# A change to a kernel

A Trainium2 kernel in raw Bass. Each change is traced through the code before it is run; then its result is given, and at the end why.

## The inputs

From the reference program:

~~~python
kernel_name = 'mk_seq_preln_d1_jaxref_r8_d3a063'
~~~

The reference program's inputs, by name, type and shape:

~~~text
L0_attn_hidden_states: float32 [16, 256, 128]
L0_attn_attn_norm_w: float32 [128]
L0_attn_Wq: float32 [128, 64]
L0_attn_Wk: float32 [128, 64]
L0_attn_Wv: float32 [128, 128]
L0_attn_Wg: float32 [128, 128]
L0_attn_Wgk1: float32 [128, 16]
L0_attn_Wgk2: float32 [16, 64]
L0_attn_bgk2: float32 [64]
L0_attn_gnorm_w: float32 [32]
L0_attn_Wo: float32 [128, 128]
L0_attn_mlp_norm_w: float32 [128]
L0_attn_W_gate: float32 [128, 352]
L0_attn_W_up: float32 [128, 352]
L0_attn_W_down: float32 [352, 128]
L0_ffn_ew: float32 [6, 3]
L0_ffn_act_w: float32 [6]
L0_ffn_We: float32 [20, 128, 128]
L0_ffn_be: float32 [20, 128]
L0_ffn_Wq: float32 [6, 128, 128]
L0_ffn_Wk: float32 [6, 128, 128]
L0_ffn_Wv: float32 [6, 128, 128]
L0_ffn_Wo: float32 [6, 128, 128]
L0_ffn_ln_g: float32 [128]
L0_ffn_ln_b: float32 [128]
~~~

## The kernel

This version passes the check below. Parts that the changes do not touch are left out, as marked.

~~~python
from contextlib import ExitStack
import numpy as np
import concourse.bass as bass
from concourse import mybir
ALU = mybir.AluOpType
ACT = mybir.ActivationFunctionType
AX_X = mybir.AxisListType.X
F32 = mybir.dt.float32
F32R = mybir.dt.float32r
BF16 = mybir.dt.bfloat16
U32 = mybir.dt.uint32
P = 128
D = 128
BATCH, T = 16, 256
TILES = BATCH * T // P
LN_EPS, RMS_EPS, FFN_LN_EPS = 1e-5, 1e-6, 1e-6
GH, DK, DV, CHUNK = 4, 16, 32, 64
QK = GH * DK
GATE_NORM = 16.0
RANK = 16
MLP = 352
MT = 3
MROWS = [128, 128, MLP - 256]
TPI = 4
TOK = TPI * P
ITERS = TILES // TPI
BPI = TOK // T
NODES, MAX_PREV, EDGES = 6, 5, 20
H, DH = 8, 16
PAIRS = H // 2
KT = T // P
LIVE = 8
GROUPS = BATCH // LIVE
STEPS = NODES * LIVE * GROUPS
VW = 32
GCOL = 4
JH = H // 2
HALF = P // 2
PARTS = 3
KROWS = PARTS * DH
MROW = 3
MCOLS = 2 * MROW * JH
UNITS = 8
S_AT, M_AT, X_AT, D_AT, Z_AT, W_AT, V_AT = 2, 3, 4, 5, 6, 7, 8
FYS = 3
STACKS = 5
VALS = 3
FIRST_RING = (0, 1, 2)
RING = ((4, 5), (0, 1), (2, 6))
ORDER = (("x", 0), ("s", 0), ("s", 1), ("x", 1), ("x", 2), ("s", 2), ("x", 3), ("s", 3))
IN, OUT = 3, 7
EARLY = 3
TAILS = {8: ITERS - 2, 12: ITERS - 1}
K_HI, K_LO, Q_HI, Q_LO = range(4)
def graph():
    out, at = [], 0
    for c in range(NODES):
        n = min(c + 1, MAX_PREV)
        s = c - n
        out.append(dict(e=(at + n - 1, at, at + n // 2), src=(c - 1, s, s + n // 2)))
        at += n
    return out
GRAPH = graph()
LOGS = "natural_log_exp_and_others"
def mlp_bank(m, j):
    first = 4 if isinstance(j, int) and j == ITERS - 1 else 6
    return first + (0, 1, 0, 0, 1, 1, 0, 1)[m]
def fold_bank(c):
    return (3, 0, 3, 0, 3, 7)[c]
class Event:
    def __init__(self, sem, place, events):
        self.sem, self.place, self.events = sem, place, events
    def at(self, n):
        return n * self.events + self.place
C_ID, C_CUM, C_MASK, C_MEAN, C_HEAD, C_STATE, C_SIGN, C_END = 0, 128, 256, 768, 896, 900, 1028, 1029
def constants():
# ... lines 77 to 81 left out
    c[:, C_MASK:C_MASK + GH * P] = np.tile(causal, (1, GH))
# ... lines 83 to 88 left out
def build(nc, a, consts, out):
    ds = bass.ds
    with ExitStack() as ctx:
        def sb(name, shape, dt=F32):
            return ctx.enter_context(nc.sbuf_tensor(name, shape, dt))
        def sem(name):
            return ctx.enter_context(nc.semaphore(name))
        bank = [ctx.enter_context(nc.psum_tensor(f"bank{n}", [P, 512], F32)) for n in range(8)]
        def quads(n):
            return bank[n][:, :].rearrange("p (t d) -> p t d", t=4)
# ... lines 99 to 107 left out
        xall = sb("xall", [P, TILES, D])
# ... lines 109 to 115 left out
        eps_col = sb("eps_col", [P, 1])
# ... lines 117 to 123 left out
        lng = sb("lng", [P, 2, D])
# ... lines 125 to 136 left out
        UW = 22760
# ... lines 138 to 140 left out
            def carve(*dims, rows=P):
                n = int(np.prod(dims))
                v = region[0:rows, at[0]:at[0] + n]
                at[0] += n
                assert at[0] <= UW, at[0]
                if len(dims) == 2:
                    v = v.rearrange("p (a b) -> p a b", a=dims[0])
                elif len(dims) == 3:
                    v = v.rearrange("p (a b c) -> p a b c", a=dims[0], b=dims[1])
                return v
            return carve, at
        carve, used = carver()
# ... lines 153 to 170 left out
        sq = carve(TOK)
# ... lines 172 to 189 left out
        carve, used = carver()
# ... lines 191 to 202 left out
        carve, used = carver()
        probT = [carve(KT * H, T) for _ in range(2)]
        rec = carve(KT * H)
        ctxc = carve(T)
        ctxT = carve(T)
        fy = [carve(KT, D) for _ in range(FYS)]
        fyn = carve(KT, D)
        fst = carve(KT, 6)
        fag = carve(KT, 2)
        fmean = carve(KT)
        fr = carve(KT)
        frt = carve(3, KT)
        node = carve(LIVE, NODES - 1, T)
        used[0] = max(used[0], first_end)
        vaug = [carve(KT, H * VW) for _ in range(VALS)]
        mx = [carve(KT * 2 * JH) for _ in range(2)]
        mrest = carve(KT * 2 * JH)
        x1n = carve(TPI, D)
        st2 = carve(TPI, 6)
        mv2 = carve(TPI, 2)
        ve3 = carve(TPI)
        rr3 = carve(TPI)
        rt3 = carve(TPI)
        def names(text):
            return {n: sem(n) for n in text.split()}
        def chain(name, events):
            one, events = sem(name), events.split()
            return {e: Event(one, k + 1, len(events)) for k, e in enumerate(events)}
        L = names("x_first x_half x_in const_in wa_in gk_in wo_in mlp_in cols_in nodew_in wout_in scal_in ln_in")
        S = names("wa_ok we_t we_c fold_ps fold_ok be_c "
                  "bias_w wz_ok am0 pads_ok eps_ok one_ok ones_ok heads_ok scaled_ok prep_d")
        A = names("xn_ok h_ok hT_ps hT_ok z_ps b_ps eb_ok qkp_ps qke_ok qbd_ok "
# ... lines 235 to 237 left out
        B = names("qk_ps v_ps2 qk_ok hi_ok lo_ok vals_ok s_ps max_ok mhi_ok mrest_ok mmid_ok mlo_ok mt_ps mt_ok x_ps exp_ok pv_ok "
                  "node_ok vones off_ok out_ok out_stored last_stored")
        A.update(chain("ln1", "bn1 mv1 ve_ok rl ra rb rc rstd1_ok"))
        A.update(chain("rms2", "ve2_ok r2l r2a r2b r2c rstd2_ok"))
        A.update(chain("ln2", "bn2 mv2 ve3_ok r3l r3a r3b r3c rstd3_ok"))
        B.update(chain("fsum", "fin_read fbn fag_ok"))
        B.update(chain("fin", "frl fra frb frc frd fr_ok fnb_ok fyn_ok"))
        B.update(chain("fout", "fg_ok"))
        A.update(chain("logsig", "zb_ok za_ok e_ok l_ok gl_ok"))
        A.update(chain("state", "kvs_ok s2m_ok s2_ok s3m_ok s3_ok"))
        A.update(chain("outs", "o_ps o_ok"))
        A.update(chain("heads", "sq_ok ms_ps msl_ok rstd_ok u_ok at_ps x2_ok ss_ok"))
        S.update(chain("gk", "gk1_t gk1_c gk_ps"))
        S.update(chain("bias", "bias_ps bias_c bo_ps bo_ok bias_f nb_b nb_ps"))
        B.update(chain("ctx", "outT_ok rec_ok ctxc_ok ctxT_ok node_ps"))
        a_ps = [sem(f"a_ps{t}") for t in range(TPI)]
        stacked = [sem(f"stacked{r}") for r in range(STACKS)]
        m_in = [sem(f"m_in{n}") for n in range(2)]
        x_d = a["L0_attn_hidden_states"].rearrange("b t d -> (b t) d").rearrange("(n p) d -> p n d", p=P)
        out_d = out.rearrange("b t d -> (b t) d").rearrange("(n t p) d -> n p t d", t=KT, p=P)
        def col(v):
            return v.rearrange("(d a) -> d a", a=1)
        def slots(eng, body, prepare={}):
            for n in range(-1, 3):
                body(*(m if m >= 0 else None for m in (n + 1, n, n - 1, n - 2)))
                if n in prepare:
                    prepare[n]()
            with eng.Fori(3, ITERS - 1) as n:
                body(n + 1, n, n - 1, n - 2)
            for n in range(ITERS - 1, ITERS + 2):
                body(*(m if m < ITERS else None for m in (n + 1, n, n - 1, n - 2)))
                if n in prepare:
                    prepare[n]()
        class Step:
            def __init__(self, n):
                self.n = n
                self.c, self.lb = n % (NODES * LIVE) // LIVE, n % LIVE
                self.f = n // (NODES * LIVE) * LIVE + self.lb
                self.last = self.c == NODES - 1
            def nodes(self):
                whole, rest = divmod(self.n, NODES * LIVE)
                return whole * (NODES - 1) * LIVE + min(rest + 1, (NODES - 1) * LIVE)
            def uses(self, ring):
                return self.n // ring + 1
        def late(j):
            if j is None or isinstance(j, int) and (j == 0 or j == ITERS - 1):
                return None
            return j - 1
        def at_slot(t, behind):
            return Step(t - behind) if 0 <= t - behind < STEPS else None
        def node_slots(body):
            for t in range(EARLY, STEPS + W_AT):
                body(*stages(t))
        def stages(t):
            return (t, *(at_slot(t, n) for n in (0, S_AT, M_AT, X_AT, D_AT, Z_AT, W_AT, V_AT)))
        def place(t, kind, k):
            return t * len(ORDER) + ORDER.index((kind, k))
        def holder(p):
            for q in range(p - len(RING), EARLY * len(ORDER) - 1, -len(RING)):
                kind, k = ORDER[q % len(ORDER)]
                n = at_slot(q // len(ORDER), S_AT if kind == "s" else X_AT)
                if n is not None:
                    return kind, n.n * UNITS + 2 * k
            return None
        def s_bank(s, k, e):
            if s.n + S_AT < EARLY:
                return bank[FIRST_RING[(2 * k + e) % len(FIRST_RING)]]
            return bank[RING[place(s.n + S_AT, "s", k) % len(RING)][e]]
        def x_bank(x, k, e):
            return bank[RING[place(x.n + X_AT, "x", k) % len(RING)][e]]
        def unit(k):
            return k // 2, k % 2
        def update(bb, c):
            at = (bb * KT + c // 2) * D
            return bank[3][(c % 2) * QK:(c % 2) * QK + QK, at:at + D]
        def ends(bb, c):
            at = bb * T + (c + 1) * CHUNK - 1
            return eb[0:QK, at:at + 1]
        def decay(bb, c):
            at = bb * T + (c + 1) * CHUNK - 1
            return eb[:, at:at + 1]
        def final_root(eng, z):
            f = z.f
            eng.wait_ge(B["fra"].sem, B["fra"].at(f))
            eng.tensor_tensor(frt[:, 0, :], fr, fr, ALU.mult)
            eng.tensor_scalar(frt[:, 1, :], fr, 1.5, None, ALU.mult)
            eng.tensor_scalar(fmean, fag[:, :, 0], -1.0, None, ALU.mult)
            eng.tensor_scalar(frt[:, 2, :], fag[:, :, 1], FFN_LN_EPS, -0.5, ALU.add, ALU.mult).then_inc(B["frb"].sem, 1)
            eng.wait_ge(B["frb"].sem, B["frb"].at(f))
            eng.tensor_tensor(frt[:, 0, :], frt[:, 0, :], frt[:, 2, :], ALU.mult).then_inc(B["frc"].sem, 1)
            eng.wait_ge(B["frc"].sem, B["frc"].at(f))
            eng.tensor_tensor(frt[:, 0, :], frt[:, 0, :], fr, ALU.mult).then_inc(B["frd"].sem, 1)
            eng.wait_ge(B["frd"].sem, B["frd"].at(f))
            eng.tensor_tensor(fr, frt[:, 0, :], frt[:, 1, :], ALU.add).then_inc(B["fr_ok"].sem, 1)
            eng.wait_ge(B["fr_ok"].sem, B["fr_ok"].at(f))
            eng.tensor_tensor(fmean, fmean, fr, ALU.mult).then_inc(B["fnb_ok"].sem, 1)
        def final_scale(eng, w):
            f = w.f
            tiles = xall[:, ds(f * KT, KT), :]
            eng.wait_ge(B["fyn_ok"].sem, B["fyn_ok"].at(f))
            eng.tensor_tensor(fyn, fyn, lng[:, 0:1, :].to_broadcast([P, KT, D]), ALU.mult).then_inc(B["fg_ok"].sem, 1)
            eng.wait_ge(B["fg_ok"].sem, B["fg_ok"].at(f))
            eng.tensor_tensor(tiles, fyn, tiles, ALU.add).then_inc(B["out_ok"], 1)
        block = ctx.enter_context(nc.Block())
        @block.sync
        def _(sp):
            sp.dma_start(xall[:, 0:TPI, :], x_d[:, 0:TPI, :]).then_inc(L["x_first"], 16)
            sp.dma_start(cst[:, :], consts).then_inc(L["const_in"], 16)
            sp.dma_start(wa[:, 0:QK], a["L0_attn_Wq"]).then_inc(L["wa_in"], 16)
            sp.dma_start(wa[:, QK:2 * QK], a["L0_attn_Wk"]).then_inc(L["wa_in"], 16)
            sp.dma_start(wa[:, 2 * QK:2 * QK + D], a["L0_attn_Wv"]).then_inc(L["wa_in"], 16)
            sp.dma_start(wa[:, 2 * QK + D:], a["L0_attn_Wg"]).then_inc(L["wa_in"], 16)
            sp.dma_start(wo[:, :], a["L0_attn_Wo"]).then_inc(L["wo_in"], 16)
            sp.dma_start(wgu[:, 0, :], a["L0_attn_W_gate"]).then_inc(L["mlp_in"], 16)
            sp.dma_start(wgu[:, 1, :], a["L0_attn_W_up"]).then_inc(L["mlp_in"], 16)
            sp.dma_start(wd[:, 0:2, :], a["L0_attn_W_down"][0:256, :].rearrange("(m p) d -> p m d", p=P)).then_inc(L["mlp_in"], 16)
            sp.dma_start(wd[0:MROWS[2], 2, :], a["L0_attn_W_down"][256:MLP, :]).then_inc(L["mlp_in"], 16)
            sp.dma_start(xall[:, TPI:TILES // 2, :], x_d[:, TPI:TILES // 2, :]).then_inc(L["x_half"], 16)
            sp.dma_start(be_rows, a["L0_ffn_be"]).then_inc(L["nodew_in"], 16)
            sp.dma_start(we_raw, a["L0_ffn_We"].rearrange("e d n -> d e n")).then_inc(L["nodew_in"], 16)
            for j, w in enumerate(("Wq", "Wk", "Wv")):
                sp.dma_start(wqkv_raw[:, j, :, :], a["L0_ffn_" + w].rearrange("c d n -> d c n")).then_inc(L["nodew_in"], 16)
            sp.dma_start(wo_raw, a["L0_ffn_Wo"].rearrange("c d n -> d c n")).then_inc(L["nodew_in"], 16)
            sp.dma_start(xall[:, TILES // 2:, :], x_d[:, TILES // 2:, :]).then_inc(L["x_in"], 16)
            for h in range(H):
                at = VW * (h % GCOL) + DH * (h // GCOL)
                sp.dma_start(w_out[at:at + DH, :, :], a["L0_ffn_Wo"][:, DH * h:DH * h + DH, :].rearrange("c d n -> d c n")).then_inc(L["wout_in"], 16)
            def stack(a):
                r, old = a.n % STACKS, at_slot(a.n, STACKS)
                if old is not None:
                    sp.wait_ge(B["x_ps"], old.n * UNITS + UNITS)
                for blk, (k, q) in enumerate(((K_HI, Q_HI), (K_HI, Q_LO), (K_LO, Q_HI))):
                    if blk == 0:
                        sp.wait_ge(B["hi_ok"], a.n + 1)
                    if blk == 1:
                        sp.wait_ge(B["lo_ok"], a.n + 1)
                    for s in range(2):
                        to = HALF * s + DH * blk
                        sp.dma_start(st[r][to:to + DH, :, :].bitcast(F32),
                                     hl[a.n % 2][HALF * s:HALF * s + HALF, k:q + 1:q - k, :].bitcast(F32))\
                            .then_inc(stacked[r], 16)
            def maxima_rows(m):
                old = at_slot(m.n, 2)
                if old is not None:
                    sp.wait_ge(B["x_ps"], old.n * UNITS + UNITS)
                else:
                    sp.wait_ge(S["ones_ok"], 3)
                sp.wait_ge(B["mt_ok"], m.n + 1)
                for s in range(2):
                    of = s * MROW * JH
                    sp.dma_start(mst[m.n % 2][HALF * s:HALF * s + MROW, :, :], mrows[m.n % 2][of:of + MROW * JH, :]).then_inc(m_in[m.n % 2], 16)
            def phase(t, a, s, m, x, d, z, w, v):
                if m is not None:
                    maxima_rows(m)
                if a is not None:
                    stack(a)
            for t in range(EARLY):
                phase(*stages(t))
            node_slots(phase)
            sp.wait_ge(B["out_ok"], BATCH)
            sp.dma_start(out_d[BATCH - 1], xall[:, (BATCH - 1) * KT:BATCH * KT, :]).then_inc(B["last_stored"], 16)
            sp.wait_ge(B["last_stored"], 16)
        @block.gpsimd
        def _(pool):
            pool.memset(ones[:, :], 1.0).then_inc(S["ones_ok"], 1)
            for n in range(2):
                pool.memset(mst[n][:, :, :], 0.0).then_inc(S["ones_ok"], 1)
            pool.dma_start(scal[:, 0:18], a["L0_ffn_ew"].rearrange("a b -> (a b)").partition_broadcast(P)).then_inc(L["scal_in"], 16)
            pool.dma_start(scal[:, 18:24], a["L0_ffn_act_w"].partition_broadcast(P)).then_inc(L["scal_in"], 16)
            pool.dma_start(lng[:, 0, :], a["L0_ffn_ln_g"].partition_broadcast(P)).then_inc(L["ln_in"], 16)
            pool.dma_start(lng[:, 1, :], a["L0_ffn_ln_b"].partition_broadcast(P)).then_inc(L["ln_in"], 16)
            pool.memset(eps_col[:, :], RMS_EPS).then_inc(S["eps_ok"], 1)
            pool.memset(one_col[:, :], 1.0).then_inc(S["one_ok"], 1)
            pool.memset(qbd, 0.0).then_inc(S["pads_ok"], 1)
# ... lines 412 to 416 left out
            def first(f, i, k, j):
# ... lines 418 to 431 left out
                if k is not None:
                    tiles = xall[:, ds(TPI * k, TPI), :]
                    pool.tensor_tensor(tiles, x2, tiles, ALU.add).then_inc(A["res_ok"], 1)
                if i is not None:
                    for c, (got, scaled, did) in ((1, ("kvs_ok", "s2m_ok", "s2_ok")), (2, ("s2_ok", "s3m_ok", "s3_ok"))):
# ... lines 437 to 443 left out
            def split(a):
                to = hl[a.n % 2]
                old = at_slot(a.n, 2)
                if old is not None:
                    pool.wait_ge(stacked[old.n % STACKS], 96 * old.uses(STACKS))
                pool.wait_ge(B["qk_ok"], a.n + 1)
                pool.tensor_tensor(to[:, 0::2, :], qk[a.n % 2], one_col[:, :].unsqueeze(2).to_broadcast([P, 2, T]), ALU.mult)\
                    .then_inc(B["hi_ok"], 1)
                pool.wait_ge(B["hi_ok"], a.n + 1)
                pool.tensor_tensor(to[:, 1::2, :], qk[a.n % 2], to[:, 0::2, :].bitcast(F32), ALU.subtract)\
                    .then_inc(B["lo_ok"], 1)
            def last_offset(z):
                tiles = xall[:, ds(z.f * KT, KT), :]
                pool.wait_ge(A["xn2_ok"], ITERS)
                pool.tensor_tensor(tiles, tiles, lng[:, 1:2, :].to_broadcast([P, KT, D]), ALU.add).then_inc(B["off_ok"], 1)
            def split_maxima(m):
                old = at_slot(m.n, 2)
                if old is not None:
                    pool.wait_ge(B["mt_ps"], old.n + 1)
                pool.wait_ge(B["max_ok"], m.n * UNITS + UNITS)
                flat = mx[m.n % 2].rearrange("p (t s j) -> p t s j", t=KT, s=2)
                rest = mrest.rearrange("p (t s j) -> p t s j", t=KT, s=2)
                hi, mid, low = (mxp[m.n % 2][:, :, :, i, :] for i in range(MROW))
                one = one_col[:, :].unsqueeze(2).unsqueeze(3).to_broadcast([P, KT, 2, JH])
                pool.tensor_tensor(hi, flat, one, ALU.mult).then_inc(B["mhi_ok"], 1)
                pool.wait_ge(B["mhi_ok"], m.n + 1)
                pool.tensor_tensor(rest, flat, hi, ALU.subtract).then_inc(B["mrest_ok"], 1)
                pool.wait_ge(B["mrest_ok"], m.n + 1)
                pool.tensor_tensor(mid, rest, one, ALU.mult).then_inc(B["mmid_ok"], 1)
                pool.wait_ge(B["mmid_ok"], m.n + 1)
                pool.tensor_tensor(low, rest, mid, ALU.subtract).then_inc(B["mlo_ok"], 1)
# ... lines 475 to 487 left out
            def value_ones():
                pool.wait_ge(S["fold_ok"], NODES)
                pool.wait_ge(S["bias_ps"].sem, S["bias_ps"].at(0))
                for n in range(VALS):
                    v = vaug[n].rearrange("p k (h w) -> p k h w", w=VW)
                    pool.memset(v[:, :, :, DH + 1:], 0.0)
                    pool.memset(v[:, :, :, DH:DH + 1], 1.0).then_inc(B["vones"], 1)
            pool.wait_ge(S["one_ok"], 1)
            slots(pool, first, {0: stack_heads, ITERS - 1: value_ones})
            def phase(t, a, s, m, x, d, z, w, v):
                if m is not None:
                    split_maxima(m)
                if w is not None and w.last and w.n < STEPS - 1:
                    final_root(pool, w)
                if v is not None and v.last and v.n < STEPS - 1:
                    pool.wait_ge(B["off_ok"], v.f + 1)
                    final_scale(pool, v)
                if z is not None and z.c == 3:
                    last_offset(z)
                if a is not None:
                    split(a)
                if v is not None and v.last and v.n < STEPS - 1:
                    pool.wait_ge(B["out_ok"], v.f + 1)
                    pool.dma_start(out_d[v.f], xall[:, v.f * KT:v.f * KT + KT, :]).then_inc(B["out_stored"], 16)
            pool.wait_ge(L["ln_in"], 32)
            for t in range(1, EARLY):
                phase(*stages(t))
            node_slots(phase)
            pool.wait_ge(B["out_stored"], 16 * (BATCH - 1))
        @block.scalar
        def _(act):
            act.dma_start(wgk1, a["L0_attn_Wgk1"]).then_inc(L["gk_in"], 16)
            act.dma_start(wgk2, a["L0_attn_Wgk2"]).then_inc(L["gk_in"], 16)
            act.dma_start(cols[:, 0:1], col(a["L0_attn_attn_norm_w"])).then_inc(L["cols_in"], 16)
            act.dma_start(bgk[:, :], a["L0_attn_bgk2"].partition_broadcast(P)).then_inc(L["gk_in"], 16)
            act.dma_start(cols[:, 1:2], col(a["L0_attn_mlp_norm_w"])).then_inc(L["cols_in"], 16)
            for h in range(GH):
                act.dma_start(cols[DV * h:DV * h + DV, 2:3], col(a["L0_attn_gnorm_w"])).then_inc(L["cols_in"], 16)
            act.preload_act_table_set(LOGS)
            act.wait_ge(S["gk1_t"].sem, S["gk1_t"].at(0))
            act.activation(wgk1T, bank[6][0:RANK, 0:P], ACT.Copy).then_inc(S["gk1_c"].sem, 1)
            def first(f, i, k, j):
# ... lines 530 to 566 left out
                if i is not None:
                    act.wait_ge(A["g_ps"], i + 1)
                    act.activation(sg, bank[0][:, :], ACT.Tanh, scale=0.5).then_inc(A["eg_ok"], 1)
                if j is not None:
                    gate_tanh(j, 2)
# ... lines 572 to 597 left out
                if i is not None:
# ... lines 599 to 604 left out
                    act.wait_ge(A["ms_ps"].sem, A["ms_ps"].at(i))
                    act.activation(sq, bank[5][:, :], ACT.Ln, bias=eps_col[:, 0:1]).then_inc(A["msl_ok"].sem, 1)
                    act.wait_ge(A["msl_ok"].sem, A["msl_ok"].at(i))
                    act.activation(sq, sq, ACT.Exp, scale=-0.5).then_inc(A["rstd_ok"].sem, 1)
                if f is not None:
                    act.wait_ge(A["b_ps"], f + 1)
                    act.activation(eb, bank[1][:, :], ACT.Exp, scale=sign_col).then_inc(A["eb_ok"], 1)
                    act.wait_ge(A["v_ps"], f + 1)
                    act.activation(vsb, quads(4), ACT.Copy).then_inc(A["v_ok"], 1)
            def inverse_root(v, r, n, ready, log, done, sems=A, scale=1.0, bias=0.0):
                act.wait_ge(sems[ready].sem, sems[ready].at(n))
                act.activation(r, v, ACT.Ln, scale=scale, bias=bias).then_inc(sems[log].sem, 1)
                act.wait_ge(sems[log].sem, sems[log].at(n))
                act.activation(r, r, ACT.Exp, scale=-0.5).then_inc(sems[done].sem, 1)
            def copy_qk(a):
                act.wait_ge(B["qk_ps"], a.n + 1)
                old = at_slot(a.n, 2)
                if old is not None:
                    act.wait_ge(B["lo_ok"], old.n + 1)
                act.activation(qk[a.n % 2][:, 0, :], bank[IN][:, 0:T], ACT.Identity, bias=bcol[:, a.c, 1:2])
                act.activation(qk[a.n % 2][:, 1, :], bank[IN][:, T:2 * T], ACT.Identity, bias=bcol[:, a.c, 0:1]).then_inc(B["qk_ok"], 1)
            def copy_xT(j, of):
                act.wait_ge(A["xT_ps"], j + 1)
                act.activation(xT[:, ds(j * TOK, TOK)], bank[of][:, :], ACT.Copy).then_inc(A["xT_ok"], 1)
            def gate_tanh(j, m):
                act.wait_ge(A["gate_ps"], j * MT + m + 1)
                if m == 2:
                    act.wait_ge(A["hid_ok"], j * MT + m - 1)
                act.activation(eg[0:MROWS[m], m % 2, :], bank[mlp_bank(m, j)][0:MROWS[m], :], ACT.Tanh, scale=0.5).then_inc(A["eg2_ok"], 1)
            def transposed_weights(c):
                act.wait_ge(S["we_t"], c + 1)
                if c >= 2:
                    act.wait_ge(S["fold_ps"], c - 1)
                act.activation(weT[:, c % 2, :], bank[6 + c % 2][:, 0:3 * D], ACT.Copy).then_inc(S["we_c"], 1)
            def later_weights():
                for c in range(2, NODES):
                    transposed_weights(c)
            def exps(x, k):
                g, kt = unit(k)
                for e in range(2):
                    u = x.n * UNITS + 2 * k + e
                    act.wait_ge(B["x_ps"], u + 1)
                    if x.n > 1 and k == 0 and e == 0:
                        act.wait_ge(B["pv_ok"], x.n - 1)
                    to = probT[x.n % 2][:, kt * H:kt * H + H, :].rearrange("p (j s) q -> p j s q", s=2)[:, 2 * g:2 * g + 2, e, :]
                    act.activation(to, x_bank(x, k, e)[:, :].rearrange("p (j q) -> p j q", j=2), ACT.Exp).then_inc(B["exp_ok"], 1)
            def copy_node(z):
                act.wait_ge(B["node_ps"].sem, B["node_ps"].at(z.n))
                act.activation(node[:, z.lb, z.c, :], bank[OUT][:, T:2 * T], ACT.Identity, bias=bcol[:, z.c, 2:3])\
                    .then_inc(B["node_ok"], 1)
            def copy_vals(m):
                act.wait_ge(B["v_ps2"], m.n + 1)
                if m.n < VALS:
                    act.wait_ge(B["vones"], m.n + 1)
                v = vaug[m.n % VALS].rearrange("p k (h w) -> p k h w", w=VW)
                act.activation(v[:, :, :, 0:DH], bank[IN][:, 0:T].rearrange("p (k h d) -> p k h d", k=KT, h=H), ACT.Copy).then_inc(B["vals_ok"], 1)
            def copy_rows(m):
                act.wait_ge(B["mt_ps"], m.n + 1)
                old = at_slot(m.n, 2)
                if old is not None:
                    act.wait_ge(m_in[old.n % 2], 32 * old.uses(2))
                act.activation(mrows[m.n % 2][:, :], bank[IN][0:MCOLS, 0:P].bitcast(BF16), ACT.Copy).then_inc(B["mt_ok"], 1)
            def final_rows(z):
                act.wait_ge(B["fnb_ok"].sem, B["fnb_ok"].at(z.f))
                if z.f > 0:
                    act.wait_ge(B["out_ok"], z.f)
                for t in range(KT):
                    n = act.activation(fyn[:, t, :], fy[z.f % FYS][:, t, :], ACT.Identity, scale=fr[:, t:t + 1], bias=fmean[:, t:t + 1])
                n.then_inc(B["fyn_ok"].sem, 1)
            def phase(t, a, s, m, x, d, z, w, v):
                if x is not None:
                    exps(x, 0)
                if w is not None and w.last:
                    if w.f > 0:
                        act.wait_ge(B["fyn_ok"].sem, B["fyn_ok"].at(w.f - 1))
                    inverse_root(fag[:, :, 1], fr, w.f, "fag_ok", "frl", "fra", B, bias=eps_col[:, 0:1])
                if t - 6 in TAILS:
                    copy_xT(TAILS[t - 6], IN)
                if m is not None:
                    copy_rows(m)
                if x is not None:
                    exps(x, 1)
                if t - 3 in TAILS:
                    inverse_root(ve3, rr3, TAILS[t - 3], "ve3_ok", "r3l", "r3a")
                if x is not None:
                    exps(x, 2)
                if a is not None:
                    copy_qk(a)
                if x is not None:
                    exps(x, 3)
                if d is not None and not d.last:
                    copy_node(d)
                if m is not None:
                    copy_vals(m)
                if w is not None and w.last:
                    final_rows(w)
            slots(act, first, {0: later_weights})
            act.preload_act_table_set(LOGS)
            node_slots(phase)
        @block.vector
        def _(dve):
            def scale_q(c):
                return scal[:, 3 * c:3 * c + 1]
            def first(f, i, k, j):
                if k is not None:
                    dve.wait_ge(A["t1_ok"], k + 1)
                    dve.wait_ge(A["rstd_ok"].sem, A["rstd_ok"].at(k))
                    dve.tensor_tensor(uu, osb, sq, ALU.mult).then_inc(A["u_ok"].sem, 1)
                if i is not None:
                    dve.wait_ge(A["eb_ok"], i + 1)
# ... lines 715 to 729 left out
                if k is not None:
                    dve.wait_ge(A["at_ps"].sem, A["at_ps"].at(k))
                    dve.wait_ge(A["xn_ok"], k + 1)
                    if j is not None:
                        dve.wait_ge(A["res_ok"], j + 1)
                    dve.tensor_tensor(x2, quads(5), xn, ALU.add).then_inc(A["x2_ok"].sem, 1)
                if isinstance(i, int) and i == 1:
                    scale_fold(4)
# ... lines 738 to 741 left out
                if f is not None:
                    moments(bst, mv, f, "mv1")
                    dve.wait_ge(A["mv1"].sem, A["mv1"].at(f))
                    dve.tensor_scalar(ve[:, 0, :], mv[:, :, 1], LN_EPS, None, ALU.add)
                    dve.tensor_scalar(ve[:, 1, :], mv[:, :, 1], 1.0 + RMS_EPS, RMS_EPS * LN_EPS, ALU.mult, ALU.add).then_inc(A["ve_ok"].sem, 1)
                if e is not None:
                    dve.wait_ge(A["rstd3_ok"].sem, A["rstd3_ok"].at(e))
# ... lines 749 to 759 left out
                if k is not None:
                    dve.wait_ge(A["ss_ok"].sem, A["ss_ok"].at(k))
                    dve.tensor_scalar(ve2, ss, 1.0 / D, RMS_EPS, ALU.mult, ALU.add).then_inc(A["ve2_ok"].sem, 1)
                    newton(dve, ve2, rr2, rt2, k, "r2a", "r2b", "r2c", "rstd2_ok")
                if i is not None:
# ... lines 765 to 830 left out
            def moments(stats, mv, n, done):
                for t in range(TPI):
                    k = dve.bn_aggr(mv[:, t, :], stats[:, t, :])
                k.then_inc(A[done].sem, 1)
            def newton(eng, v, r, t, n, first, second, third, done, A=A):
                eng.wait_ge(A[first].sem, A[first].at(n))
                eng.tensor_tensor(t, r, r, ALU.mult).then_inc(A[second].sem, 1)
                eng.wait_ge(A[second].sem, A[second].at(n))
                eng.scalar_tensor_tensor(t, t, -0.5, v, ALU.mult, ALU.mult).then_inc(A[third].sem, 1)
                eng.wait_ge(A[third].sem, A[third].at(n))
                eng.scalar_tensor_tensor(r, t, 1.5, r, ALU.add, ALU.mult).then_inc(A[done].sem, 1)
            def add_mlp(j):
                dve.wait_ge(A["y_ps"], j + 1)
                dve.wait_ge(A["res_ok"], j + 1)
                tiles = xall[:, ds(TPI * j, TPI), :]
                dve.tensor_tensor(tiles, quads(mlp_bank(6, j)), tiles, ALU.add).then_inc(A["x1_ok"], 1)
            def x1_stats(j, tiles=range(TPI)):
                dve.wait_ge(L["x_in"], 16)
                dve.wait_ge(A["x1_ok"], j + 1)
                for t in tiles:
                    n = dve.bn_stats(st2[:, t, :], xall[:, ds(TPI * j + t, 1), :])
                if t == TPI - 1:
                    n.then_inc(A["bn2"].sem, 1)
            def x1_moments(j):
                moments(st2, mv2, j, "mv2")
                dve.wait_ge(A["mv2"].sem, A["mv2"].at(j))
                dve.tensor_scalar(ve3, mv2[:, :, 1], LN_EPS, None, ALU.add).then_inc(A["ve3_ok"].sem, 1)
            def x1_norm(j, tiles=range(TPI)):
                newton(dve, ve3, rr3, rt3, j, "r3a", "r3b", "r3c", "rstd3_ok")
                dve.wait_ge(A["rstd3_ok"].sem, A["rstd3_ok"].at(j))
                x1_rows(j, tiles)
            def x1_rows(j, tiles):
                for t in tiles:
                    n = dve.tensor_scalar(x1n[:, t, :], xall[:, ds(TPI * j + t, 1), :].squeeze(1), mv2[:, t, 0:1], rr3[:, t:t + 1],
                                          ALU.subtract, ALU.mult)
                if t == TPI - 1:
                    n.then_inc(A["xn2_ok"], 1)
            def silu_gate(j, m):
                n = MROWS[m]
                dve.wait_ge(A["eg2_ok"], j * MT + m + 1)
                dve.scalar_tensor_tensor(eg[0:n, m % 2, :], eg[0:n, m % 2, :], 1.0, bank[mlp_bank(m, j)][0:n, :], ALU.add, ALU.mult)\
                    .then_inc(A["si_ok"], 1)
            def times_up(j, m):
                n = MROWS[m]
                dve.wait_ge(A["up_ps"], j * MT + m + 1)
                dve.wait_ge(A["si_ok"], j * MT + m + 1)
                dve.tensor_tensor(hid[0:n, m, :], bank[mlp_bank(MT + m, j)][0:n, :], eg[0:n, m % 2, :], ALU.mult).then_inc(A["hid_ok"], 1)
            def scores(i, t):
                dve.wait_ge(S["am0"], 1)
                dve.wait_ge(a_ps[t], i + 1)
                dve.copy_predicated(am[:, t, :], causal, bank[[4, 1][t % 2]][:, :]).then_inc(A["am_ok"], 1)
            def scale_first():
                dve.wait_ge(L["cols_in"], 16 * 6)
                dve.wait_ge(S["gk_ps"].sem, S["gk_ps"].at(0))
                dve.tensor_scalar(wz[:, :], bank[6][:, 128:128 + QK], cols[:, 0:1], None, ALU.mult).then_inc(S["wz_ok"], 1)
                dve.wait_ge(L["wa_in"], 64)
                dve.tensor_scalar(wa[:, 0:QK], wa[:, 0:QK], cols[:, 0:1], float(DK) ** -0.5, ALU.mult, ALU.mult)
                dve.tensor_scalar(wa[:, QK:], wa[:, QK:], cols[:, 0:1], None, ALU.mult).then_inc(S["wa_ok"], 1)
            def scale_fold(c):
                dve.wait_ge(S["fold_ps"], c + 1)
                src = bank[fold_bank(c)]
                dve.tensor_scalar(w_fold[:, c, 0, :], src[:, 0:D], scale_q(c), float(DH) ** -0.5, ALU.mult, ALU.mult)
                for j in range(1, 3):
                    k = dve.tensor_scalar(w_fold[:, c, j, :], src[:, j * D:(j + 1) * D], scal[:, 3 * c + j:3 * c + j + 1], None, ALU.mult)
                k.then_inc(S["fold_ok"], 1)
# ... lines 896 to 906 left out
            def biases():
# ... lines 908 to 919 left out
                dve.wait_ge(S["bias_w"], 1)
                dve.tensor_tensor(bcol[:, :, 2:3], bcol[:, :, 2:3], bprod[:, :, 3:4], ALU.add).then_inc(S["bias_f"].sem, 1)
                dve.wait_ge(S["bias_f"].sem, S["bias_f"].at(0))
                dve.tensor_copy(nb5w, bcol[:, NODES - 1, 2:3].to_broadcast([P, D])).then_inc(S["nb_b"].sem, 1)
            def last_bias():
                dve.wait_ge(S["nb_ps"].sem, S["nb_ps"].at(0))
                dve.tensor_copy(nb5[:, :], bank[6][:, 256:256 + D]).then_inc(S["prep_d"], 1)
            def maxes(s, k, halves=(0, 1)):
                qt, g = unit(k)
                for e in halves:
                    dve.wait_ge(B["s_ps"], s.n * UNITS + 2 * k + e + 1)
                    old = at_slot(s.n, 2)
                    if old is not None and k == 0 and e == 0:
                        dve.wait_ge(B["mlo_ok"], old.n + 1)
                    to = (qt * 2 + e) * JH + 2 * g
                    dve.tensor_reduce(mx[s.n % 2][:, to:to + 2], s_bank(s, k, e)[:, :].rearrange("p (j k) -> p j k", j=2), AX_X, ALU.max,
                                      negate=True).then_inc(B["max_ok"], 1)
            def normalise(d):
                blocks = outT.rearrange("p (g b w) -> p g b w", g=2, w=VW)
                dve.wait_ge(B["pv_ok"], d.n + 1)
                dve.transpose(outT, bank[OUT][:, :]).then_inc(B["outT_ok"].sem, 1)
                dve.wait_ge(B["outT_ok"].sem, B["outT_ok"].at(d.n))
                dve.reciprocal(rec.rearrange("p (g b) -> p g b", g=2), blocks[:, :, :, DH]).then_inc(B["rec_ok"].sem, 1)
                dve.wait_ge(B["rec_ok"].sem, B["rec_ok"].at(d.n))
                dve.tensor_tensor(ctxc.rearrange("p (b g d) -> p g b d", g=2, d=DH), blocks[:, :, :, 0:DH],
                                  rec.rearrange("p (g b) -> p g b", g=2).unsqueeze(3).to_broadcast([P, 2, T // VW, DH]), ALU.mult)\
                    .then_inc(B["ctxc_ok"].sem, 1)
            def transpose_back(d):
                if d.n > 0:
                    dve.wait_ge(B["node_ps"].sem, B["node_ps"].at(d.n - 1))
                dve.wait_ge(B["ctxc_ok"].sem, B["ctxc_ok"].at(d.n))
                dve.transpose(ctxT, ctxc).then_inc(B["ctxT_ok"].sem, 1)
            def final_sum(z):
                dve.wait_ge(B["node_ps"].sem, B["node_ps"].at(z.n))
                if z.f >= FYS:
                    dve.wait_ge(B["fyn_ok"].sem, B["fyn_ok"].at(z.f - FYS))
                dve.tensor_tensor(fy[z.f % FYS], bank[OUT][:, T:2 * T].rearrange("p (t d) -> p t d", t=KT),
                                  nb5[:, :].unsqueeze(1).to_broadcast([P, KT, D]), ALU.add).then_inc(B["fin_read"].sem, 1)
            def final_stats(z):
                dve.wait_ge(B["fin_read"].sem, B["fin_read"].at(z.f))
                for t in range(KT):
                    k = dve.bn_stats(fst[:, t, :], fy[z.f % FYS][:, t, :])
                k.then_inc(B["fbn"].sem, 1)
                dve.wait_ge(B["fbn"].sem, B["fbn"].at(z.f))
                if z.f > 0:
                    dve.wait_ge(B["fnb_ok"].sem, B["fnb_ok"].at(z.f - 1))
                for t in range(KT):
                    k = dve.bn_aggr(fag[:, t, :], fst[:, t, :])
                k.then_inc(B["fag_ok"].sem, 1)
            def phase(t, a, s, m, x, d, z, w, v):
                if z is not None and z.last:
                    final_sum(z)
                if s is not None:
                    maxes(s, 0)
                if w is not None and w.n == STEPS - 1:
                    final_root(dve, w)
                    dve.wait_ge(L["ln_in"], 32)
                    dve.wait_ge(B["off_ok"], BATCH)
                    final_scale(dve, w)
                if s is not None:
                    maxes(s, 1)
                if d is not None:
                    normalise(d)
                if s is not None:
                    maxes(s, 2, (0,))
                if d is not None:
                    transpose_back(d)
                if z is not None and z.last:
                    final_stats(z)
                if s is not None:
                    maxes(s, 2, (1,))
                    maxes(s, 3)
                if t in TAILS:
                    x1_stats(TAILS[t], (0, 1))
                if t - 1 in TAILS:
                    x1_stats(TAILS[t - 1], (2, 3))
                if t - 2 in TAILS:
                    dve.wait_ge(A["bn2"].sem, A["bn2"].at(TAILS[t - 2]))
                    x1_moments(TAILS[t - 2])
                if t - 3 in TAILS:
                    x1_norm(TAILS[t - 3], (0, 1))
                if t - 4 in TAILS:
                    x1_rows(TAILS[t - 4], (2, 3))
            slots(dve, first, {0: scale_weights, 2: last_bias})
            node_slots(phase)
        @block.tensor
        def _(pe):
            def mm(o, w, x, start=True, stop=True, skip=False):
                return pe.matmul(o, w, x, start=start, stop=stop, skip_group_check=skip)
            def warm(n, to=7):
                pe.wait_ge(S["ones_ok"], 1)
                for _ in range(n):
                    mm(quads(to), ones[:, :], ones[:, :].unsqueeze(1).to_broadcast([P, 4, P]))
# ... lines 1013 to 1167 left out
            def transpose_n(k):
                pe.wait_ge(A["n_ok"], k + 1)
                for t in range(TPI):
                    n = pe.transpose(bank[5][:, t * P:(t + 1) * P], nn[:, t, :], ident)
                n.then_inc(A["nT_ps"], 1)
            def mlp_out(j):
                pe.wait_ge(A["si_ok"], j * MT + MT)
                for m in range(MT):
                    if m == MT - 1:
                        pe.wait_ge(A["hid_ok"], j * MT + MT)
                    for t in range(TPI):
                        n = mm(bank[mlp_bank(6, j)][:, t * P:(t + 1) * P], hid[0:MROWS[m], m, t * P:(t + 1) * P], wd[0:MROWS[m], m, :],
                               start=(m == 0 and t == 0), stop=(m == MT - 1), skip=True)
                n.then_inc(A["y_ps"], 1)
            def transpose_x1(j, to):
                pe.wait_ge(A["xn2_ok"], j + 1)
                for t in range(TPI):
                    n = pe.transpose(bank[to][:, t * P:(t + 1) * P], x1n[:, t, :], ident)
                n.then_inc(A["xT_ps"], 1)
            def source(s, n):
                return xT[:, s.f * T:s.f * T + T] if n < 0 else node[:, s.lb, n, :]
# ... lines 1189 to 1203 left out
            def project_v(m, a):
                if a is not None:
                    pe.wait_ge(B["qk_ok"], a.n + 1)
                else:
                    pe.wait_ge(B["mt_ok"], m.n + 1)
                    pe.wait_ge(B["vals_ok"], m.n)
                for kt in range(KT):
                    k = mm(bank[IN][:, kt * P:(kt + 1) * P], source(m, GRAPH[m.c]["src"][2])[:, kt * P:(kt + 1) * P], w_fold[:, m.c, 2, :])
                k.then_inc(B["v_ps2"], 1)
            def heads_scores(i, t):
                mm(bank[[4, 1][t % 2]][:, :].rearrange("p (h c) -> p h c", h=GH), qke[:, t * P:(t + 1) * P],
                   qbd[:, :, t * P:(t + 1) * P]).then_inc(a_ps[t], 1)
            def gate(j, m):
                mm(bank[mlp_bank(m, j)][0:MROWS[m], :], wgu[:, 0, m * P:m * P + MROWS[m]], nT).then_inc(A["gate_ps"], 1)
            def up(j, m):
                mm(bank[mlp_bank(MT + m, j)][0:MROWS[m], :], wgu[:, 1, m * P:m * P + MROWS[m]], nT).then_inc(A["up_ps"], 1)
            def stacked_heads(j, c):
                return wqkv_raw[:, 2, c, :] if j == 2 else wqk[:, j, c, :]
            def fold_transposes(c):
                if c >= 2:
                    pe.wait_ge(S["we_c"], c - 1)
                for j in range(3):
                    k = pe.transpose(bank[6 + c % 2][:, j * D:(j + 1) * D], we_raw[:, GRAPH[c]["e"][j], :], ident)
                k.then_inc(S["we_t"], 1)
            def fold_products(c):
                pe.wait_ge(S["we_c"], c + 1)
                if c in (2, 3, 4):
                    pe.wait_ge(S["fold_ok"], c - 1)
                for j in range(3):
                    k = mm(bank[fold_bank(c)][:, j * D:(j + 1) * D], weT[:, c % 2, j * D:(j + 1) * D], stacked_heads(j, c))
                k.then_inc(S["fold_ps"], 1)
# ... lines 1235 to 1245 left out
            def folded():
                pe.wait_ge(S["bo_ok"].sem, S["bo_ok"].at(0))
            def last_bias():
                pe.wait_ge(S["nb_b"].sem, S["nb_b"].at(0))
                mm(bank[6][:, 256:256 + D], nb5w, ident).then_inc(S["nb_ps"].sem, 1)
                pe.wait_ge(S["prep_d"], 1)
# ... lines 1252 to 1310 left out
                        pe.wait_ge(B["fin_read"].sem, B["fin_read"].at(old.f))
# ... lines 1312 to 1334 left out
            def phase(t, a, s, m, x, d, z, w, v):
                def burst(xs, ss):
                    if x is not None:
                        for k in xs:
                            weights(x, k)
                    if s is not None:
                        for k in ss:
                            scores(s, k)
                burst((0,), (0, 1))
                if t - 6 in TAILS:
                    pe.wait_ge(B["vals_ok"], m.n)
                    transpose_x1(TAILS[t - 6], IN)
                if d is not None:
                    pv(d)
                if t - 6 in TAILS:
                    pe.wait_ge(A["xT_ok"], TAILS[t - 6] + 1)
                if m is not None:
                    transpose_maxima(m)
                burst((1, 2), (2,))
                if t in (EARLY, EARLY + 1):
                    warm(2, OUT)
                if a is not None:
                    project_qk(a)
                burst((3,), (3,))
                if t in (EARLY, EARLY + 1):
                    warm(2, OUT)
                if d is not None:
                    project(d)
                if m is not None:
                    project_v(m, a)
# ... lines 1365 to 1367 left out
_INS = ['L0_attn_hidden_states', 'L0_attn_attn_norm_w', 'L0_attn_Wq', 'L0_attn_Wk', 'L0_attn_Wv', 'L0_attn_Wg', 'L0_attn_Wgk1',
# ... lines 1369 to 1371 left out
def kernel(**inputs):
# ... lines 1373 to 1376 left out
    for name in _INS:
        v = np.ascontiguousarray(inputs[name])
        arrays[f"in_{name}"] = v
        aps[name] = nc.dram_tensor(f"in_{name}", v.shape, mybir.dt.from_np(v.dtype), kind="ExternalInput").ap()
    arrays["in_constants"] = constants()
    consts = nc.dram_tensor("in_constants", (P, C_END), F32, kind="ExternalInput").ap()
    out = nc.dram_tensor("out_0", (BATCH, T, D), F32, kind="ExternalOutput").ap()
# ... lines 1384 to 1387 left out
~~~

## The check

Each version is built for the chip and then run in the instruction-level simulator with its race detector on. The run must end, and the outputs must be finite and agree with the reference within bounds. A version can fail by a data race, a semaphore race, a deadlock, NaN or inf, wrong values, a read of memory that it has not written, or a refusal by the build. The simulator fills memory that was never written with NaN and refuses most reads of bytes that still belong to an earlier tile. The race detector takes semaphore waits and drains, with what follows from them, as order. Queue order serves between TensorE's matmuls and transposes, except in the row-tile case below; on another engine it does not order a compute instruction's write after an earlier compute instruction's read, whatever the distance. It also counts as data races, when nothing orders them, two engines on one PSUM bank and 32-partition quadrant, reads included; two matmuls from different row tiles of one tiling mode into one bank and quadrant; and two Pool instructions in which different Q7 cores both read or both write the same 16 partitions, the cores being counted from each operand's start partition. A wait on an engine's compute instruction covers its earlier compute instructions. Most reads of SBUF or PSUM bytes last written under another tensor's name are refused, padding included.

## Change 1, to the kernel above

~~~diff
--- before.py
+++ after.py
@@ -43,6 +43,7 @@
 UNITS = 8
 S_AT, M_AT, X_AT, D_AT, Z_AT, W_AT, V_AT = 2, 3, 4, 5, 6, 7, 8
 FYS = 3
+LATE = BATCH - 2
 STACKS = 5
 VALS = 3
 FIRST_RING = (0, 1, 2)
@@ -212,6 +213,11 @@
         fmean = carve(KT)
         fr = carve(KT)
         frt = carve(3, KT)
+        lag = [carve(KT, 2) for _ in range(LATE, BATCH)]
+        lroot = [carve(KT) for _ in range(LATE, BATCH)]
+        lmean = [carve(KT) for _ in range(LATE, BATCH)]
+        lhalf = [carve(KT) for _ in range(LATE, BATCH)]
+        lrt = [carve(KT) for _ in range(LATE, BATCH)]
         node = carve(LIVE, NODES - 1, T)
         used[0] = max(used[0], first_end)
         vaug = [carve(KT, H * VW) for _ in range(VALS)]
@@ -250,6 +256,8 @@
         S.update(chain("gk", "gk1_t gk1_c gk_ps"))
         S.update(chain("bias", "bias_ps bias_c bo_ps bo_ok bias_f nb_b nb_ps"))
         B.update(chain("ctx", "outT_ok rec_ok ctxc_ok ctxT_ok node_ps"))
+        E = [names(f"bn{f} ag{f} half{f} log{f} exp{f} sq{f} cube{f} root{f} mean{f} rows{f} gain{f} done{f}") for f in range(LATE, BATCH)]
+        E = [{n.rstrip("0123456789"): e for n, e in one.items()} for one in E]
         a_ps = [sem(f"a_ps{t}") for t in range(TPI)]
         stacked = [sem(f"stacked{r}") for r in range(STACKS)]
         m_in = [sem(f"m_in{n}") for n in range(2)]
@@ -394,9 +402,11 @@
             for t in range(EARLY):
                 phase(*stages(t))
             node_slots(phase)
-            sp.wait_ge(B["out_ok"], BATCH)
-            sp.dma_start(out_d[BATCH - 1], xall[:, (BATCH - 1) * KT:BATCH * KT, :]).then_inc(B["last_stored"], 16)
-            sp.wait_ge(B["last_stored"], 16)
+            for f in range(LATE, BATCH):
+                for t in range(KT):
+                    sp.wait_ge(E[f - LATE]["done"], t + 1)
+                    sp.dma_start(out_d[f][:, t:t + 1, :], xall[:, f * KT + t:f * KT + t + 1, :]).then_inc(B["last_stored"], 16)
+            sp.wait_ge(B["last_stored"], 16 * KT * (BATCH - LATE))
         @block.gpsimd
         def _(pool):
             pool.memset(ones[:, :], 1.0).then_inc(S["ones_ok"], 1)
@@ -497,23 +507,23 @@
             def phase(t, a, s, m, x, d, z, w, v):
                 if m is not None:
                     split_maxima(m)
-                if w is not None and w.last and w.n < STEPS - 1:
+                if w is not None and w.last and w.f < LATE:
                     final_root(pool, w)
-                if v is not None and v.last and v.n < STEPS - 1:
+                if v is not None and v.last and v.f < LATE:
                     pool.wait_ge(B["off_ok"], v.f + 1)
                     final_scale(pool, v)
                 if z is not None and z.c == 3:
                     last_offset(z)
                 if a is not None:
                     split(a)
-                if v is not None and v.last and v.n < STEPS - 1:
+                if v is not None and v.last and v.f < LATE:
                     pool.wait_ge(B["out_ok"], v.f + 1)
                     pool.dma_start(out_d[v.f], xall[:, v.f * KT:v.f * KT + KT, :]).then_inc(B["out_stored"], 16)
             pool.wait_ge(L["ln_in"], 32)
             for t in range(1, EARLY):
                 phase(*stages(t))
             node_slots(phase)
-            pool.wait_ge(B["out_stored"], 16 * (BATCH - 1))
+            pool.wait_ge(B["out_stored"], 16 * LATE)
         @block.scalar
         def _(act):
             act.dma_start(wgk1, a["L0_attn_Wgk1"]).then_inc(L["gk_in"], 16)
@@ -664,6 +674,11 @@
                 if old is not None:
                     act.wait_ge(m_in[old.n % 2], 32 * old.uses(2))
                 act.activation(mrows[m.n % 2][:, :], bank[IN][0:MCOLS, 0:P].bitcast(BF16), ACT.Copy).then_inc(B["mt_ok"], 1)
+            def late_root(k):
+                act.wait_ge(E[k]["ag"], 1)
+                act.activation(lroot[k], lag[k][:, :, 1], ACT.Ln, bias=eps_col[:, 0:1]).then_inc(E[k]["log"], 1)
+                act.wait_ge(E[k]["log"], 1)
+                act.activation(lroot[k], lroot[k], ACT.Exp, scale=-0.5).then_inc(E[k]["exp"], 1)
             def final_rows(z):
                 act.wait_ge(B["fnb_ok"].sem, B["fnb_ok"].at(z.f))
                 if z.f > 0:
@@ -674,10 +689,12 @@
             def phase(t, a, s, m, x, d, z, w, v):
                 if x is not None:
                     exps(x, 0)
-                if w is not None and w.last:
+                if w is not None and w.last and w.f < LATE:
                     if w.f > 0:
                         act.wait_ge(B["fyn_ok"].sem, B["fyn_ok"].at(w.f - 1))
                     inverse_root(fag[:, :, 1], fr, w.f, "fag_ok", "frl", "fra", B, bias=eps_col[:, 0:1])
+                if z is not None and z.last and z.f >= LATE:
+                    late_root(z.f - LATE)
                 if t - 6 in TAILS:
                     copy_xT(TAILS[t - 6], IN)
                 if m is not None:
@@ -696,7 +713,7 @@
                     copy_node(d)
                 if m is not None:
                     copy_vals(m)
-                if w is not None and w.last:
+                if w is not None and w.last and w.f < LATE:
                     final_rows(w)
             slots(act, first, {0: later_weights})
             act.preload_act_table_set(LOGS)
@@ -966,16 +983,53 @@
                 for t in range(KT):
                     k = dve.bn_aggr(fag[:, t, :], fst[:, t, :])
                 k.then_inc(B["fag_ok"].sem, 1)
+            def late_stats(k):
+                y = fy[(LATE + k) % FYS]
+                dve.wait_ge(B["fin_read"].sem, B["fin_read"].at(LATE + k))
+                for t in range(KT):
+                    n = dve.bn_stats(fst[:, t, :], y[:, t, :])
+                n.then_inc(E[k]["bn"], 1)
+                dve.wait_ge(E[k]["bn"], 1)
+                for t in range(KT):
+                    n = dve.bn_aggr(lag[k][:, t, :], fst[:, t, :])
+                n.then_inc(E[k]["ag"], 1)
+                dve.wait_ge(E[k]["ag"], 1)
+                dve.tensor_scalar(lhalf[k], lag[k][:, :, 1], FFN_LN_EPS, -0.5, ALU.add, ALU.mult)
+                dve.tensor_scalar(lmean[k], lag[k][:, :, 0], -1.0, None, ALU.mult).then_inc(E[k]["half"], 1)
+            def late_rows(k):
+                y = fy[(LATE + k) % FYS]
+                dve.wait_ge(E[k]["exp"], 1)
+                dve.tensor_tensor(lrt[k], lroot[k], lroot[k], ALU.mult).then_inc(E[k]["sq"], 1)
+                dve.wait_ge(E[k]["half"], 1)
+                dve.wait_ge(E[k]["sq"], 1)
+                dve.tensor_tensor(lrt[k], lrt[k], lhalf[k], ALU.mult).then_inc(E[k]["cube"], 1)
+                dve.wait_ge(E[k]["cube"], 1)
+                dve.scalar_tensor_tensor(lroot[k], lrt[k], 1.5, lroot[k], ALU.add, ALU.mult).then_inc(E[k]["root"], 1)
+                dve.wait_ge(E[k]["root"], 1)
+                dve.tensor_tensor(lmean[k], lmean[k], lroot[k], ALU.mult).then_inc(E[k]["mean"], 1)
+                dve.wait_ge(E[k]["mean"], 1)
+                for t in range(KT):
+                    dve.tensor_scalar(y[:, t, :], y[:, t, :], lroot[k][:, t:t + 1], lmean[k][:, t:t + 1], ALU.mult, ALU.add)\
+                        .then_inc(E[k]["rows"], 1)
+            def late_scale(k):
+                f = LATE + k
+                y = fy[f % FYS]
+                dve.wait_ge(L["ln_in"], 32)
+                dve.wait_ge(B["off_ok"], BATCH)
+                for t in range(KT):
+                    dve.wait_ge(E[k]["rows"], t + 1)
+                    dve.tensor_tensor(y[:, t, :], y[:, t, :], lng[:, 0, :], ALU.mult).then_inc(E[k]["gain"], 1)
+                for t in range(KT):
+                    at = f * KT + t
+                    dve.wait_ge(E[k]["gain"], t + 1)
+                    dve.tensor_tensor(xall[:, at, :], y[:, t, :], xall[:, at, :], ALU.add).then_inc(E[k]["done"], 1)
             def phase(t, a, s, m, x, d, z, w, v):
                 if z is not None and z.last:
                     final_sum(z)
+                if z is not None and z.last and z.f >= LATE:
+                    late_stats(z.f - LATE)
                 if s is not None:
                     maxes(s, 0)
-                if w is not None and w.n == STEPS - 1:
-                    final_root(dve, w)
-                    dve.wait_ge(L["ln_in"], 32)
-                    dve.wait_ge(B["off_ok"], BATCH)
-                    final_scale(dve, w)
                 if s is not None:
                     maxes(s, 1)
                 if d is not None:
@@ -984,11 +1038,17 @@
                     maxes(s, 2, (0,))
                 if d is not None:
                     transpose_back(d)
-                if z is not None and z.last:
+                if z is not None and z.last and z.f < LATE:
                     final_stats(z)
                 if s is not None:
                     maxes(s, 2, (1,))
                     maxes(s, 3)
+                if z is not None and z.last and z.f >= LATE:
+                    if z.f > LATE:
+                        late_scale(z.f - 1 - LATE)
+                    late_rows(z.f - LATE)
+                    if z.n == STEPS - 1:
+                        late_scale(z.f - LATE)
                 if t in TAILS:
                     x1_stats(TAILS[t], (0, 1))
                 if t - 1 in TAILS:
~~~

### Trace

1. The hunks, in order.
 - Constants: `LATE = BATCH - 2` = 14.
 - Carve: `lag`, `lroot`, `lmean`, `lhalf`, `lrt` enter before `node`, two of each. That is 2*(4+2+2+2+2) = 24 floats, so `node` moves up by 24.
 - Semaphores: `E` holds two dicts of twelve semaphores (`bn14` ... `done15`), with digits stripped from the keys.
 - SP tail: four per-tile stores, each after `E[..]["done"]`, then a wait for 16*2*2 = 64 on `last_stored`.
 - Pool: `final_root`, `final_scale` and the store are limited to f < 14; the final wait becomes 16*14.
 - ACT: new `late_root`; `inverse_root` and `final_rows` limited to f < 14.
 - DVE: new `late_stats`, `late_rows`, `late_scale`; the `final_root`/`final_scale` block of the last step is removed; `final_stats` is limited to f < 14.

2. Space. Third carve up to `node`: `probT` 8192, `rec` 16, `ctxc` and `ctxT` 512, `fy` 768, `fyn` 256, `fst` 12, `fag` 4, `fmean`+`fr`+`frt` 10, new 24, `node` 10240: 20034 floats. After it come `vaug` 1536 and 32+16+512+24+8+12 = 604, giving 22174 of `UW` = 22760. If `first_end` is larger than 20034, it set the total before the change too, and that total passed the assert. The carve fits by 586 floats (2344 bytes) or is unchanged.

3. Names and semaphore count. `n.rstrip("0123456789")` turns `bn14` into `bn`, and the two dicts stay separate. The printed semaphores, with a partly hidden `A` list, come to somewhat over a hundred; 24 more stay well under the 256 per core which the Trainium skill gives.

4. Which slots run the late path? STEPS = 6*8*2 = 96. `Step.last` means c = 5, that is n = 40..47 (f = 0..7) and n = 88..95 (f = 8..15). So f = 14 is n = 94 and f = 15 is n = 95. With Z_AT = 6, f = 14 is z at t = 100 and f = 15 is z at t = 101. `node_slots` runs t = 3..102, so both are reached, and f = 13 (n = 93) is still v at t = 101.

5. Who else used the parts removed? `final_stats` for f = 14 and 15 used to increment `fbn` and `fag_ok`. `final_root`, `inverse_root`, `final_rows` and `final_scale` incremented the `fin` and `fout` chains and `out_ok`. Each chain is one semaphore: `return {e: Event(one, k + 1, len(events)) ...}` with `return n * self.events + self.place`. A target therefore assumes that every event of every earlier n was posted on that one semaphore. Any wait at f = 15 on a chain from which f = 14's events were taken needs a count.

6. The `fin` chain: among its waits are `fnb_ok` at(z.f) and `fyn_ok` at(w.f-1), both now for f at most 13. `final_sum` waits `fyn_ok` at(z.f - 3), for z.f = 15 at(12). All fall within the fully posted range. `final_rows` waits `out_ok` >= z.f, at most 13, and Pool posts 14 of them. `fout` is waited at f at most 13. These close.

7. The `fsum` chain is "fin_read fbn fag_ok": three events, places 1, 2, 3. The increments printed are one in `final_sum` (`.then_inc(B["fin_read"].sem, 1)`), one each in `final_stats` for `fbn` and `fag_ok`.
 - f = 0: `final_sum` makes 1 = at(0) for `fin_read`; `final_stats` makes 2 and 3.
 - f = 7: starts at 21; `fin_read` 22, then 23, 24.
 - f = 13: starts at 39; `fin_read` 40, then 41, 42.
 - f = 14: `final_sum` makes 43. `late_stats(0)` waits `B["fin_read"].at(14)` = 14*3+1 = 43, met. Its statistics post `E[0]["bn"]` and `E[0]["ag"]`, not the `fsum` semaphore, which stays at 43.
 - f = 15: `final_sum` makes 44. `late_stats(1)` waits `B["fin_read"].at(15)` = 15*3+1 = 46.

8. Can anything raise 44 to 46? `if z is not None and z.last and z.f < LATE: final_stats(z)` excludes both late sequences, and no other printed line posts this semaphore. `project` is partly left out, but its printed line is a wait, `pe.wait_ge(B["fin_read"].sem, B["fin_read"].at(old.f))`. Had a hidden line posted extra increments, the targets at three per f would not have matched in the version that passes. So the count stops at 44.

9. Does DVE get as far as t = 101? At t = 100: `final_sum(14)` waits `node_ps` for n = 94 and `fyn_ok` at(11). `late_stats(0)` writes `fst`, whose last reader was `bn_aggr` of f = 13; the wait on `fin_read` 43 is on a later DVE instruction and covers it. `E[0]["ag"]` then releases `late_root(0)` on ACT. ACT before that waits `fyn_ok` at(12) and `fag_ok` at(13) = 42, both posted. DVE goes on to `normalise` and `transpose_back` for n = 95, then `late_rows(0)` after `E[0]["exp"]`. No cycle appears up to there.

10. Races in the part that does run. `lroot`: ACT writes Ln, waits `log`, writes Exp; DVE reads after `exp`. `lhalf` and `lmean` both precede the `half` increment, which is waited before `cube`. `lrt` is rewritten after `sq`, `lroot` in place after `cube`, `lmean` after `root`, and the rows after `mean`. `y` was read by `bn_stats`, and the `bn` wait orders the later write. Each [P,1] scalar is waited for before use; the Trainium skill's VectorE page reports stale reads of such a scalar on one engine with no semaphore between two consecutive ops. The operands are SBUF fp32, and none of these ops is on Pool or touches PSUM.

11. The moved `node` and new small buffers share bytes with first-phase carves, some of them left out. The late buffers are first written at t = 100, long after every engine has passed its `slots`; `copy_node` follows `node_ps`, which follows Pool's `hi_ok` and DVE's own work of the node phase. Nothing printed points to a clash.

12. What follows the stuck wait at t = 101? `late_scale(0)` comes after `late_stats(1)` in the same DVE slot, so `E[0]["done"]` is never posted. SP stays at `sp.wait_ge(E[f - LATE]["done"], t + 1)` for f = 14, t = 0. ACT stays in `late_root(1)` at `E[1]["ag"]`. No other engine can release DVE.

13. Weighing. Space, names and the ordering inside the late path of f = 14 hold. The missing two increments of f = 14 leave `fsum` at 44 where 46 is awaited, on every schedule. The forecast is a hang on DVE at the second late sequence, before any of the last two outputs is stored.

Verdict before the run: it deadlocks (chance of passing: 2 in 100).

### Result

The version deadlocked.

~~~text
DeadlockException: Deadlock detected!
simulate(): machine quiescent with 13 timeline(s) still parked — deadlock:
  The program has branches, so an instruction said to be still to come may never run.
  Core 0: DVE is stuck at I-9832 (BNStats, kernel.py:990): fsum (Sem190) is 44 and must be >= 46. Everything found on this core that adds to it has run; DVE I-9830 (TensorTensor, kernel.py:973) is the last in program order.
  Core 0: SP is stuck at I-1323 (DMACopy, kernel.py:408): done14 (Sem211) is 0 and must be >= 1. DVE I-9847 (TensorTensor, kernel.py:1025) would add 1, but comes 9 instructions after I-9832, where DVE is stuck; 1 more instruction would add to it.
~~~

## Trying a fix

Step 7 found this fault: DVE's I-9832 is the first `bn_stats` of `late_stats(1)`, `fsum` stands at 44, and the wait asks 15*3+1 = 46. SP's `done14` at 0 follows. From f = 14 on, each sequence posts only `fin_read`, so the target must advance by one.

~~~diff
--- before.py
+++ after.py
@@ -986,5 +986,5 @@
             def late_stats(k):
                 y = fy[(LATE + k) % FYS]
-                dve.wait_ge(B["fin_read"].sem, B["fin_read"].at(LATE + k))
+                dve.wait_ge(B["fin_read"].sem, B["fin_read"].at(LATE) + k)
                 for t in range(KT):
                     n = dve.bn_stats(fst[:, t, :], y[:, t, :])
~~~

The targets become 43 and 44, exactly what `final_sum` posts for f = 14 and 15, so both late sequences can run. No other printed wait asks for f = 15: the tensor engine's wait on `old.f` likely ends at 14, which is 43. Increment 44 follows the wait for 43 on DVE. The second late sequence and the four stores have not run yet; their printed waits close, so a hidden second fault is the main risk. Chance of passing: 88 in 100.

The patched version passed the check.

The run confirms that the new targets are reached and that the second late sequence and the four stores finish; the patched version was not run on a chip. The patch cures the fault and gives up no overlap and no part of the change, but `at(n)` no longer holds on `fsum` past the `fin_read` of f = 14. The lines that set the tensor engine's `old` are left out, so the forecast only guessed that `old.f` ends at 14. The pass bears this out: a wait there for f = 15 would still ask 46, and the run would not end.

## Why change 1 failed

The rule lies in `at(n)`, `n * self.events + self.place`: a target holds only if every earlier sequence posted all events of its chain. Before the change `final_stats` ran for every sequence and kept the count whole. A chip would hang too (not run): the wait is unsatisfiable, which the Trainium skill's page on debugging hangs lists as a cause.

The trace in hindsight. The forecast of a deadlock was right, and steps 7 and 8 decided it. Step 3's "somewhat over a hundred" rests on a partly hidden list, and step 11 on hidden first-phase carves. Step 8 puts the tensor engine's printed wait on `old.f` in `project`, but the head of the function that holds it is left out, so that place is unsupported. Whether a hidden line posts on `fsum` is settled by the message, since everything found that adds to it had run. The orderings of step 10 in the second late sequence were not reached in the failing run; the patched version, which keeps those lines, passed the simulator. The trace named no second fault, and the patched version showed none.

To carry over. When a change takes some iterations off a path that posts on a counted semaphore, recount that semaphore for every later wait on it whose target comes from a per-iteration formula.
